# Mixture-of-experts feed-forward with a shared expert and conditioned low-rank output

A Trainium2 kernel in raw Bass, and a series of changes to it. Each change is traced through the code, then its result is given.

The kernel runs 31 units, each a shared-expert tile or a routed batch of gathered rows, in two or four steps of gate, up and down products. The tensor engine writes gate and up into the PSUM banks `G[j % 2]` and `U[j % 2]`; the scalar engine applies gelu into `g[j % 2]`, and the vector engine multiplies gelu by up. The product is split into `a_hi`, copied by the scalar engine, and `a_lo`, the remainder subtracted by the vector engine, both kept in rings of four buffers that `down` reads two steps later. Weights and inputs are split the same way, and `product` adds three of the four partial products. Each engine follows its own stream, and counting semaphores such as `gate_done`, `gelu_done`, `mul_done`, `ahi_done` and `alo_done`, indexed by a running step number `q`, order the streams.

## The inputs

The reference program's inputs, by name, type and shape:

~~~text
x: float32 [128, 32, 128]
cond_8: float32 [128, 8]
L0_cond_skill_gate: float32 [8, 128, 512]
L0_cond_skill_up: float32 [8, 128, 512]
L0_cond_skill_down: float32 [8, 512, 128]
L0_cond_shared_gate: float32 [128, 512]
L0_cond_shared_up: float32 [128, 512]
L0_cond_shared_down: float32 [512, 128]
L1_cond_W_base: float32 [128, 128]
L1_cond_b_base: float32 [128]
L1_cond_As: float32 [8, 16, 128]
L1_cond_Bs: float32 [8, 128, 16]
~~~

## The kernel

This version passes the check below. Parts that the changes do not touch are left out, as marked.

~~~python
from contextlib import ExitStack
import numpy as np
import concourse.bass as bass
from concourse import mybir
P = 128
B, S, H, I = 128, 32, 128, 512
E, K = 8, 2
R, LORA_SCALE = 16, 2.0
NUM_MOE_LAYERS = 12
T = 16
N = T * S
TILES = B // T
FULL = K * B // T
HALF = E - 1
UNITS = HALF + FULL
SLOTS = T * FULL + T // 2 * HALF
NB = I // P
FIRST = 2
LAST = TILES - FIRST
ALL = TILES + UNITS
MIXED = 2 * HALF
LATE = FIRST + MIXED
GU = 2 * I
WC = GU + NB * H
X_EARLY = 4
NC = 3
CH = WC // NC
C_TRI, C_ONE, C_STEP, C_TRI8, C_B, C_TILE, C_OWN, C_IOTA, C_ID, C_END = np.cumsum(
    [0, P, P, B // (T // 2), E * E, 1, UNITS, UNITS, SLOTS, P]).tolist()
C_EARLY = C_IOTA + E
# ... lines 31 to 49 left out
def moe_lora_kernel(nc, xT, cond, condT, skill_w, shared_w, lora_w, bias, const, outT):
    f32, f32r = mybir.dt.float32, mybir.dt.float32r
    i32, u32 = mybir.dt.int32, mybir.dt.uint32
    ALU, ACT, AX = mybir.AluOpType, mybir.ActivationFunctionType, mybir.AxisListType
    ENG = mybir.EngineType
    ds = bass.ds
    with ExitStack() as ctx:
        def sb(name, shape, dt=f32):
            return ctx.enter_context(nc.sbuf_tensor(name, shape, dt))
        def bank(name):
            return ctx.enter_context(nc.psum_tensor(name, [P, N], f32))
        def sem(name):
            return ctx.enter_context(nc.semaphore(name))
# ... lines 63 to 72 left out
        g = [sb(f"g{i}", [P, N]) for i in range(2)]
        a_hi = [sb(f"a_hi{j}", [P, N], f32r) for j in range(NB)]
        a_lo = [sb(f"a_lo{j}", [P, N], f32r) for j in range(NB)]
        lora_raw = sb("lora_raw", [P, 3 * P])
        lora_hi = sb("lora_hi", [P, 3 * P], f32r)
# ... lines 78 to 129 left out
        G = [bank("G0"), bank("G1")]
        U = [bank("U0"), bank("U1")]
        D = [bank("D0"), bank("D1")]
        HB, OB = bank("HB"), bank("OB")
# ... lines 134 to 137 left out
        raw_in = [sem("raw0_in"), sem("raw1_in")]
        negmax_ready, exp_done = sem("negmax_ready"), sem("exp_done")
        chosen_ready, counts_done = sem("chosen_ready"), sem("counts_done")
        rep_ready = sem("rep_ready")
        expert_ready, slots_ready = sem("expert_ready"), sem("slots_ready")
        tables_done, tables_ready = sem("tables_done"), sem("tables_ready")
        sh_hi_done, sh_lo_done = sem("sh_hi_done"), [sem(f"sh_lo{k}_done") for k in range(NC)]
        x_hi_done, x0_lo_done, x_lo_done = sem("x_hi_done"), sem("x0_lo_done"), sem("x_lo_done")
        lora_ready, lora_hi_done, lora_split = sem("lora_ready"), sem("lora_hi_done"), sem("lora_split")
        whi_done, gate_up_lo_done = sem("whi_done"), sem("gate_up_lo_done")
        full_down_lo_done, half_down_lo_done = sem("full_down_lo_done"), sem("half_down_lo_done")
        full_gathered, half_gathered = sem("full_gathered"), sem("half_gathered")
        gate_done, up_done, down_done = sem("gate_done"), sem("up_done"), sem("down_done")
        gelu_done, mul_done = sem("gelu_done"), sem("mul_done")
        ahi_done, alo_done = sem("ahi_done"), sem("alo_done")
        y_done = sem("y_done")
        pair_done, pairs_added = sem("pair_done"), sem("pairs_added")
        zhi_done, zlo_done = sem("zhi_done"), sem("zlo_done")
        h_done, hw_done = sem("h_done"), sem("hw_done")
        hhi_done, hlo_done = sem("hhi_done"), sem("hlo_done")
        o_done, out_ready = sem("o_done"), sem("out_ready")
        stored = [sem("stored0"), sem("stored1")]
        dve_step = sem("dve_step")
        block = ctx.enter_context(nc.Block())
        LORA_ORDER = [*range(FIRST, TILES - 1), 0, 1, TILES - 1]
        TAIL = {
            5: ((xg[0][:, 0, :], xg[0][:, 1, :]), G, (a_hi[2][:], a_lo[2][:])),
            6: ((xg[1][:, 0, :], xg[1][:, 1, :]), U, (a_hi[3][:], a_lo[3][:])),
            7: ((z_hi[1][:], z_lo[1][:]), (D[1], D[0]), (a_hi[0][:], a_lo[0][:])),
        }
        def cols(t, n=N):
            return ds(t * n, n)
        def rows(kind):
            return T // 2 if kind == "h" else T
        def steps_of(kind):
            return NB // 2 if kind == "h" else NB
        def first_step(v, kind):
            if kind == "h":
                return 3 * (v - FIRST) + NB * FIRST
            if kind == "m":
                return 3 * (v - FIRST - 1) + NB * FIRST + NB // 2
            if isinstance(v, int) and v < FIRST:
                return NB * v
            return NB * (v - LATE) + NB * FIRST + 3 * MIXED
        def number(v, kind):
            if kind == "f":
                return v - LATE + HALF + 1
            return half(v - FIRST) + 1
        def splits(kind):
            if kind == "h":
                return [(0, 1, 0), (1, 1, 1)]
            if kind == "m":
                return [(0, 0, 2), (1, 1, 0), (2, 1, 1), (3, 1, 2)]
            return [(0, 1, 0), (1, 1, 1), (2, 1, 2)]
        def first_slot(v, kind):
            if kind == "h":
                return (v - FIRST) * (T // 4) + FULL * T
            if kind == "m":
                return (v - FIRST - 1) * (T // 2)
            return (v - LATE + HALF) * T
        def half(r):
            return r // 2 if isinstance(r, int) else r >> 1
        @block.sync
        def _(sp):
            sp.dma_start(logits[:], cond).then_inc(cond_in, 16)
            def load_shared(k):
                c = slice(k * CH, (k + 1) * CH)
                sp.dma_start(w_raw[1][:, c], shared_w[:, c]).then_inc(shared_in[k], 16)
            sp.dma_start(const_sb[:, 0:C_EARLY], const[:, 0:C_EARLY]).then_inc(const_in, 16)
# ... lines 207 to 213 left out
            def fetch(v, par, before=None):
                e = sp.value_load(expert_i[0:1, ds(v - FIRST, 1)], min_val=0, max_val=E - 1)
                if before == "h":
                    sp.wait_ge(half_down_lo_done, number(v - 2, before))
                elif before is not None:
                    sp.wait_ge(full_down_lo_done, number(v - 2, before))
                sp.dma_start(w_raw[par][:], skill_w[ds(e, 1)].rearrange("e p c -> p (e c)")
                             ).then_inc(raw_in[par], 16)
# ... lines 222 to 237 left out
                fetch(v, 0, "f")
                fetch(v + 1, 1, "f")
            fetch(24, 0, "f")
            for n, t in enumerate(LORA_ORDER):
                sp.wait_ge(out_ready, n + 1)
                sp.dma_start(outT[:, t * N:(t + 1) * N], out_sb[n % 2]).then_inc(stored[n % 2], 16)
            sp.wait_ge(stored[0], 16 * (TILES // 2))
            sp.wait_ge(stored[1], 16 * (TILES // 2))
        @block.tensor
        def _(pe):
            def product(out, lhs, rhs, start, stop):
                pe.matmul(out, lhs[0], rhs[0], start=start, stop=False)
                pe.matmul(out, lhs[0], rhs[1], start=False, stop=False)
                return pe.matmul(out, lhs[1], rhs[0], start=False, stop=stop)
            def down(v, par, kind, ring, j, w):
                if j == 0:
                    if not (isinstance(v, int) and v < 2):
                        pe.wait_ge(y_done, v - 1)
                    if kind != "s":
                        pe.wait_ge(half_down_lo_done if kind == "h" else full_down_lo_done, number(v, kind))
                    elif isinstance(v, int) and v == 0:
                        pe.wait_ge(sh_lo_done[2], 1)
                    elif isinstance(v, int) and v == 1:
                        pe.wait_ge(tables_ready, 1)
                pe.wait_ge(alo_done, first_step(v, kind) + j + 1)
                blocks, n = NB // steps_of(kind), rows(kind) * S
                for i in range(blocks):
                    b = blocks * j + i
                    c = slice(GU + b * H, GU + (b + 1) * H)
                    a = (ring + j) % NB
                    last = product(D[par][:, 0:n], (w[0][:, c], w[1][:, c]),
                                   (a_hi[a][:, i * n:(i + 1) * n], a_lo[a][:, i * n:(i + 1) * n]),
                                   start=b == 0, stop=b == NB - 1)
                if b == NB - 1:
                    last.then_inc(down_done, 1)
            def unit(v, par, this, before, ring, t=None, buf=None, after_step=()):
                w = (sh_hi, sh_lo) if this == "s" else (w_hi[par], w_lo[par])
                w_before = (sh_hi, sh_lo) if before == "s" else (w_hi[1 - par], w_lo[1 - par])
                blocks, n = NB // steps_of(this), rows(this) * S
                if this != "s":
                    r = v - FIRST
                    x = xg_half if this == "h" else xg[buf]
                    rhs = (x[:, 0, :], x[:, 1, :])
                    pe.wait_ge(half_gathered if this == "h" else full_gathered, number(v, this))
                else:
                    rhs = tuple(x_hl[:, ds(t * T, T), k, :] for k in range(2))
                for j in range(steps_of(this)):
                    q = first_step(v, this) + j
                    first = isinstance(v, int) and q < 2
                    if blocks * j % 2 == 0 and this != "s":
                        pe.wait_ge(gate_up_lo_done, 2 * r + 1 + blocks * j // 2)
                    if j % 2 == 0 and isinstance(v, int) and v == 0:
                        pe.wait_ge(sh_lo_done[j // 2], 1)
                    if not first:
                        pe.wait_ge(gelu_done, q - 1)
                    for i in range(blocks):
                        c = 2 * (blocks * j + i) * P
                        last = product(G[j % 2][:, i * n:(i + 1) * n], (w[0][:, c:c + P], w[1][:, c:c + P]),
                                       rhs, True, True)
                    last.then_inc(gate_done, 1)
                    if not first:
                        pe.wait_ge(alo_done, q - 1)
                    for i in range(blocks):
                        c = 2 * (blocks * j + i) * P + P
                        last = product(U[j % 2][:, i * n:(i + 1) * n], (w[0][:, c:c + P], w[1][:, c:c + P]),
                                       rhs, True, True)
                    last.then_inc(up_done, 1)
                    if j >= 2:
                        down(v, par, this, ring, j - 2, w)
                    elif before is not None:
                        k = steps_of(before)
                        down(v - 1, 1 - par, before, (ring - k) % NB, k - 2 + j, w_before)
                    for k, f, args in after_step:
                        if k == j:
                            f(*args)
            lora = [(lora_hi[:, k * P:(k + 1) * P], lora_lo[:, k * P:(k + 1) * P]) for k in range(3)]
            def lora_in_products(n, z, banks, reused=False):
                pe.wait_ge(zlo_done, n + 1)
                if reused:
                    pe.wait_ge(hlo_done, n)
                    pe.wait_ge(out_ready, n)
                product(banks[0][:], lora[0], z, True, True).then_inc(h_done, 1)
                product(banks[1][:], lora[1], z, True, False)
            def lora_out_product(n, h, banks):
                pe.wait_ge(hlo_done, n + 1)
                product(banks[1][:], lora[2], h, False, True).then_inc(o_done, 1)
# ... lines 324 to 359 left out
            def lora_steps(v, par, start=False):
                n = v - 26
                steps = [(3, lora_in_products, (n, z_parts(par), (HB, OB), not start))]
                if not start:
                    steps.append((1, lora_out_product, (n - 1, (h_hi[:], h_lo[:]), (HB, OB))))
                return steps
            def z_parts(par):
                return z_hi[par][:], z_lo[par][:]
# ... lines 368 to 374 left out
            down(30, 0, "s", 2, 2, (sh_hi, sh_lo))
            pe.wait_ge(gelu_done, first_step(ALL, "s"))
            lora_in_products(5, *TAIL[5][0:2])
            down(30, 0, "s", 2, 3, (sh_hi, sh_lo))
# ... lines 379 to 385 left out
        def _(act):
# ... lines 387 to 390 left out
            def split_x(t):
                act.wait_ge(x0_in if t == 0 else x_in[t - 1], 16)
                act.activation(x_hl[:, t * T:(t + 1) * T, 0, :],
                               acc[:, t * N:(t + 1) * N].rearrange("p (b s) -> p b s", s=S), ACT.Copy
                               ).then_inc(x_hi_done, 1)
            for k in range(NC):
                act.wait_ge(shared_in[k], 16)
                c = slice(k * CH, (k + 1) * CH)
                act.activation(sh_hi[:, c], w_raw[1][:, c], ACT.Copy).then_inc(sh_hi_done, 1)
                if k == 0:
                    split_x(0)
            for t in range(1, X_EARLY):
                split_x(t)
            def split_weights(v, par, k):
                if k == 0:
                    act.wait_ge(raw_in[par], 16 * half(v - FIRST) + 16)
                c = slice(k * CH, (k + 1) * CH)
                act.activation(w_hi[par][:, c], w_raw[par][:, c], ACT.Copy).then_inc(whi_done, 1)
            def unit(v, par, this="s", ring=2, nxt=False, between=(), after_step=()):
                for j in range(steps_of(this)):
                    q = first_step(v, this) + j
                    first = isinstance(v, int) and q < 2
                    act.wait_ge(gate_done, q + 1)
                    if not first:
                        act.wait_ge(mul_done, q - 1)
                    act.activation(g[j % 2][:], G[j % 2][:], ACT.Gelu_apprx_tanh).then_inc(gelu_done, 1)
                    for k, on, chunk in splits(this) if nxt else ():
                        if k == j:
                            split_weights(v + on, (par + on) % 2, chunk)
                    for k, f, args in between:
                        if k == j:
                            f(*args)
                    act.wait_ge(mul_done, q + 1)
                    act.activation(a_hi[(ring + j) % NB][:], U[j % 2][:], ACT.Copy).then_inc(ahi_done, 1)
                    for k, f, args in after_step:
                        if k == j:
                            f(*args)
            def split_z(n, t, out, reused=False):
                if isinstance(t, int) and t < FIRST:
                    act.wait_ge(pairs_added, LAST + t)
                else:
                    act.wait_ge(y_done, t + UNITS + 1)
                if reused:
                    act.wait_ge(o_done, n - 1)
                act.activation(out, acc[:, cols(t)], ACT.Copy).then_inc(zhi_done, 1)
            def split_h(n, out, h_bank, reused=False):
                act.wait_ge(hw_done, n + 1)
                if reused:
                    act.wait_ge(o_done, n)
                act.activation(out, h_bank[:], ACT.Copy).then_inc(hhi_done, 1)
            def output(n, par, o_bank, reused=True):
                act.wait_ge(o_done, n + 1)
                if reused:
                    act.wait_ge(stored[par], 16 * half(n))
                act.activation(out_sb[par], o_bank[:], ACT.Identity, bias=bias_sb[:, 0:1], scale=1.0
                               ).then_inc(out_ready, 1)
            def lora_steps(v, par):
                n = v - 26
                between = []
                if n > 0:
                    between = [(0, split_h, (n - 1, h_hi[:], HB, n > 1)),
                               (2, output, (n - 1, 1 - par, OB, n > 2))]
                return dict(between=between,
                            after_step=[(1, split_z, (n, v - 24, z_hi[par][:], n > 1))])
            def tables():
                act.wait_ge(tables_done, 1)
                act.activation(slot_i[:], HB[0:1, 0:SLOTS], ACT.Copy, scale=float(2 * S))
                act.activation(pos_i[:].rearrange("p b k -> p k b"),
                               D[1][0:1, 0:K * B].rearrange("p (k b) -> p k b", k=K), ACT.Copy,
                               scale=float(S)).then_inc(tables_ready, 1)
            unit(0, 0, ring=0, between=[((t - X_EARLY) // 2, split_x, (t,)) for t in range(X_EARLY, TILES)] + [(2, tables, ())])
            unit(1, 1, ring=0, nxt=True)
            unit(2, 0, "h", ring=0, nxt=True)
            with act.Fori(3, 12, 4) as v:
                unit(v, 1, "m", ring=2, nxt=True)
                unit(v + 1, 0, "h", ring=2, nxt=True)
                unit(v + 2, 1, "m", ring=0, nxt=True)
                unit(v + 3, 0, "h", ring=0, nxt=True)
            unit(15, 1, "m", nxt=True)
            with act.Fori(16, 23, 2) as v:
# ... lines 471 to 473 left out
            def split_lora():
                act.wait_ge(lora_ready, 1)
                act.activation(lora_hi[:], lora_raw[:], ACT.Copy).then_inc(lora_hi_done, 1)
            unit(25, 1, between=[(0, split_lora, ())])
            act.wait_ge(bias_in, 16)
# ... lines 479 to 492 left out
        def _(dve):
            count = [0]
            def step(instruction):
                count[0] += 1
                instruction.then_inc(dve_step, 1)
                return count[0]
            def seen(n):
                dve.wait_ge(dve_step, n)
            dve.wait_ge(cond_in, 16)
            seen(step(dve.reduce_max(negmax[:, 0:1], logits[:], AX.X)))
            dve.tensor_scalar(negmax[:, 1:2], negmax[:, 0:1], -1.0, None, ALU.mult).then_inc(negmax_ready, 1)
            dve.wait_ge(exp_done, 1)
            seen(step(dve.reciprocal(expsum[:, 1:2], expsum[:, 0:1])))
            seen(step(dve.tensor_scalar(probs[:], expd[:], expsum[:, 1:2], None, ALU.mult)))
            seen(step(dve.max(top[:], probs[:])))
            found = step(dve.max_index(top_i[:], top[:], probs[:]))
# ... lines 509 to 518 left out
            seen(inverted)
            normal = step(dve.tensor_scalar(wn[:, 0, :], top[:, 0:K], topsum[:, 1:2], None, ALU.mult))
            seen(marked)
            dve.tensor_tensor(chosen[:], hot[:, 0, :], hot[:, 1, :], ALU.add).then_inc(chosen_ready, 1)
            seen(normal)
            scale = 1.0 / NUM_MOE_LAYERS
            partly = step(dve.tensor_scalar(wn[:, 1, :], wn[:, 0, :], 1.0 - scale, None, ALU.mult))
            def split_shared(k):
                dve.wait_ge(sh_hi_done, k + 1)
                c = slice(k * CH, (k + 1) * CH)
                dve.tensor_tensor(sh_lo[:, c], w_raw[1][:, c], sh_hi[:, c].bitcast(f32), ALU.subtract
                                  ).then_inc(sh_lo_done[k], 1)
            split_shared(0)
            dve.wait_ge(x_hi_done, 1)
            dve.tensor_tensor(x_hl[:, 0:T, 1, :], acc[:, 0:N].rearrange("p (b s) -> p b s", s=S),
                              x_hl[:, 0:T, 0, :].bitcast(f32), ALU.subtract).then_inc(x0_lo_done, 1)
            rank, length = HB[:, 0:E], HB[:, E:2 * E]
            tri = const_sb[:, C_TRI8:C_B].rearrange("p (e f) -> p e f", f=E)
# ... lines 537 to 540 left out
            seen(partly)
            mixed = step(dve.scalar_tensor_tensor(wn[:, 2, :], wn[:, 0, :], scale, wn[:, 1, :], ALU.mult, ALU.add))
            seen(compared)
            counted = step(dve.reduce_sum(counts[:], more[:].rearrange("p e (c k) -> p e c k", c=2), AX.X))
# ... lines 545 to 547 left out
            seen(counted)
            left = step(dve.tensor_tensor(odd[:], counts[:, :, 0], counts[:, :, 1], ALU.subtract))
            ranked = step(dve.scalar_tensor_tensor(rest[:], counts[:, :, 1], -float(T), rank, ALU.mult, ALU.add))
            seen(left)
            masked = step(dve.tensor_tensor(before[:, 0], tri, odd[:].unsqueeze(1).to_broadcast([P, E, E]), ALU.mult))
            seen(spread)
            dve.tensor_tensor(w_rep[:, 1], w_all, w_rep[:, 0].bitcast(f32), ALU.subtract).then_inc(rep_ready, 1)
            seen(masked)
            ordered = step(dve.reduce_sum(odd_before[:], before[:, 0], AX.X))
            seen(ordered)
            halved = step(dve.scalar_tensor_tensor(halves[:], odd_before[:], float(HALF), odd[:], ALU.is_lt, ALU.mult))
            far = step(dve.scalar_tensor_tensor(at_half[:], odd_before[:], -float(T // 2), rest[:], ALU.mult, ALU.add))
            seen(halved)
            filled = step(dve.tensor_tensor(fulls[:], counts[:, :, 0], halves[:], ALU.subtract))
            inside = step(dve.scalar_tensor_tensor(in_half[:], rest[:], 0.0, halves[:], ALU.is_ge, ALU.mult))
            seen(filled)
            masked = step(dve.tensor_tensor(before[:, 1], tri, fulls[:].unsqueeze(1).to_broadcast([P, E, E]), ALU.mult))
            seen(masked)
            seen(step(dve.reduce_sum(start[:], before[:, 1], AX.X)))
            near = step(dve.scalar_tensor_tensor(at_full[:], start[:], float(T), rank, ALU.mult, ALU.add))
            seen(near)
            seen(step(dve.scalar_tensor_tensor(apart[:], at_half[:], float(SLOTS - T // 2), at_full[:], ALU.add, ALU.subtract)))
            seen(step(dve.tensor_tensor(moved[:], in_half[:], apart[:], ALU.mult)))
            seen(step(dve.tensor_tensor(place[:], at_full[:], moved[:], ALU.add)))
            seen(step(dve.tensor_tensor(place_k[:], hot[:], place[:].unsqueeze(1).to_broadcast([P, K, E]), ALU.mult)))
            placed = step(dve.reduce_sum(pos[:], place_k[:], AX.X))
            seen(placed)
# ... lines 575 to 578 left out
            def experts():
# ... lines 580 to 582 left out
                    odd_before[0:1, :].unsqueeze(1).to_broadcast(tables), ALU.is_equal))
                named = step(dve.scalar_tensor_tensor(
                    owner[:], const_sb[0:1, C_IOTA:C_IOTA + E], float(1 - E), halves[0:1, :], ALU.add, ALU.mult))
                dve.tensor_tensor(
                    past[:, :, 0:E - 1], const_sb[0:1, C_TILE:C_OWN].unsqueeze(2).to_broadcast([1, UNITS, E - 1]),
                    start[0:1, 1:E].unsqueeze(1).to_broadcast([1, UNITS, E - 1]), ALU.is_ge)
                seen(named)
                seen(step(dve.tensor_tensor(
                    past[:, :, E - 1:], own[:], owner[:].unsqueeze(1).to_broadcast(tables), ALU.mult)))
                seen(step(dve.reduce_sum(expert_f[:], past[:], AX.X)))
                dve.tensor_copy(expert_i[:, 0:UNITS], expert_f[:]).then_inc(expert_ready, 1)
            def slot_weights():
                dve.wait_ge(tables_done, 1)
                return step(dve.tensor_copy(w_slot[:], OB[:, 0:SLOTS]))
            def split_weights(v, par, k):
                dve.wait_ge(whi_done, NC * (v - FIRST) + k + 1)
                c = slice(k * CH, (k + 1) * CH)
                dve.tensor_tensor(w_lo[par][:, c], w_raw[par][:, c], w_hi[par][:, c].bitcast(f32),
                                  ALU.subtract).then_inc(full_down_lo_done if k == 2 else gate_up_lo_done, 1)
            def unit(v, par, this="s", ring=2, between=(), after_step=()):
                for j in range(steps_of(this)):
                    q = first_step(v, this) + j
                    dve.wait_ge(gelu_done, q + 1)
                    dve.wait_ge(up_done, q + 1)
                    dve.tensor_tensor(U[j % 2][:], g[j % 2][:], U[j % 2][:], ALU.mult).then_inc(mul_done, 1)
                    for k, f, args in between:
                        if k == j:
                            f(*args)
                    dve.wait_ge(ahi_done, q + 1)
                    a = (ring + j) % NB
                    dve.tensor_tensor(a_lo[a][:], U[j % 2][:], a_hi[a][:].bitcast(f32), ALU.subtract
                                      ).then_inc(alo_done, 1)
                    for k, f, args in after_step:
                        if k == j:
                            f(*args)
            def finish_routed(v, par, kind):
                m, slot = rows(kind), first_slot(v, kind)
                dve.wait_ge(down_done, v + 1)
                dve.tensor_tensor(y[:, ds(slot * S, m * S)].rearrange("p (b s) -> p b s", s=S),
                                  D[par][:, 0:m * S].rearrange("p (b s) -> p b s", s=S),
                                  w_slot[:, ds(slot, m)].unsqueeze(2).to_broadcast([P, m, S]),
                                  ALU.mult).then_inc(y_done, 1)
            def finish_shared(v, par, t):
                dve.wait_ge(down_done, v + 1)
                if not (isinstance(v, int) and v < FIRST):
                    dve.wait_ge(pairs_added, TILES if t == TILES - 1 else t - FIRST + 1)
                dve.tensor_tensor(acc[:, cols(t)], D[par][:], acc[:, cols(t)], ALU.add).then_inc(y_done, 1)
            def split_z(n, t, out, z_high):
                dve.wait_ge(zhi_done, n + 1)
                dve.tensor_tensor(out, acc[:, cols(t)], z_high.bitcast(f32), ALU.subtract
                                  ).then_inc(zlo_done, 1)
            def weigh_h(n, t, h_bank):
                dve.wait_ge(h_done, n + 1)
                dve.tensor_tensor(h_bank[:].rearrange("p (b s) -> p b s", s=S),
                                  h_bank[:].rearrange("p (b s) -> p b s", s=S),
                                  cond_er[:, ds(t * T, T)].unsqueeze(2).to_broadcast([P, T, S]),
                                  ALU.mult).then_inc(hw_done, 1)
            def split_h(n, out, h_high, h_bank):
                dve.wait_ge(hhi_done, n + 1)
                dve.tensor_tensor(out, h_bank[:], h_high.bitcast(f32), ALU.subtract).then_inc(hlo_done, 1)
            def split_steps(v, par, this, nxt):
                return [(k, split_weights, (v + on, (par + on) % 2, chunk))
                        for k, on, chunk in splits(this) if not (nxt == "h" and on == 1 and chunk == 2)]
            def mixed(v, ring, nxt="h"):
                if nxt == "h" and isinstance(v, int) and v == 3:
                    two_before = (finish_shared, (1, 1, 1))
                else:
                    two_before = (finish_routed, (v - 2, 1, "m"))
                unit(v, 1, "m", ring, [(0, *two_before)] + split_steps(v, 1, "m", nxt) +
                     [(3, finish_routed, (v - 1, 0, "h"))])
            def half_unit(v, ring):
                unit(v, 0, "h", ring, split_steps(v, 0, "h", "m"))
            def full(v, par, before="f"):
                unit(v, par, "f", 2, split_steps(v, par, "f", "f") + [(3, finish_routed, (v - 1, 1 - par, before))])
            unit(0, 0, ring=0, between=[(0, experts, ()), (1, split_shared, (2,))])
            weighed = slot_weights()
            unit(1, 1, ring=0, between=split_steps(1, 1, "s", "h") + [(3, finish_shared, (0, 0, 0))])
            half_unit(2, 0)
            seen(weighed)
# ... lines 662 to 676 left out
            def base_product():
                dve.wait_ge(lora_in, 16)
                dve.tensor_tensor(lora_raw[:, P:2 * P], lora_raw[:, P:2 * P], const_sb[:, C_ID:C_END], ALU.add
                                  ).then_inc(lora_ready, 1)
            def scale_cond():
                dve.wait_ge(cond_er_in, 16 * R)
                dve.tensor_scalar(cond_er[:], cond_er[:], LORA_SCALE, None, ALU.mult).then_inc(dve_step, 1)
            unit(24, 0, "f", 2, [(1, finish_routed, (23, 1, "f")), (2, base_product, ()), (3, scale_cond, ())])
            scaled = count[0] + 1
            def split_lora():
                dve.wait_ge(lora_hi_done, 1)
                dve.tensor_tensor(lora_lo[:], lora_raw[:], lora_hi[:].bitcast(f32), ALU.subtract
                                  ).then_inc(lora_split, 1)
            unit(25, 1, between=[(1, finish_routed, (24, 0, "f")), (2, split_lora, ())])
            seen(scaled)
            def lora_steps(v, par):
                n, t = v - 26, v - 24
                before = [(0, split_h, (n - 1, h_lo[:], h_hi[:], HB))] if n > 0 else []
                return dict(
                    between=before + [(1, finish_shared, (v - 1, 1 - par, t)),
                                      (2, split_z, (n, t, z_lo[par][:], z_hi[par][:]))],
                    after_step=[(3, weigh_h, (n, t, HB))])
# ... lines 699 to 715 left out
        def _(pool):
# ... lines 717 to 719 left out
            pool.tensor_tensor(sh_lo[:, CH:2 * CH], w_raw[1][:, CH:2 * CH], sh_hi[:, CH:2 * CH].bitcast(f32),
                               ALU.subtract).then_inc(sh_lo_done[1], 1)
            pool.wait_ge(const_rest_in, 16)
            pool.tensor_copy(ident[:], const_sb[:, C_ID:C_END]).then_inc(rep_ready, 1)
            for t in range(1, TILES):
                pool.wait_ge(x_hi_done, t + 1)
                pool.tensor_tensor(x_hl[:, t * T:(t + 1) * T, 1, :],
                                   acc[:, t * N:(t + 1) * N].rearrange("p (b s) -> p b s", s=S),
                                   x_hl[:, t * T:(t + 1) * T, 0, :].bitcast(f32), ALU.subtract
                                   ).then_inc(x_lo_done, 1)
            pool.wait_ge(tables_ready, 1)
            pool.wait_ge(x0_lo_done, 1)
            pool.wait_ge(x_lo_done, TILES - 1)
            def gather(v, kind, buf=None, after=None, its="m"):
                if after is not None:
                    its = "h" if kind == "h" else its
                    pool.wait_ge(up_done, first_step(after, its) + steps_of(its))
                _, row = nc.values_load_multi_w_load_instructions(
                    slot_i[0:1, ds(first_slot(v, kind), rows(kind))], engines=[ENG.Pool],
                    min_val=0, max_val=(B - 1) * 2 * S,
                    skip_runtime_bounds_check_because="the slots hold 64 times a batch row's number")
                flat = x_hl[:].rearrange("p b k s -> p (b k s)")
                x = xg_half if kind == "h" else xg[buf]
                for i in range(rows(kind)):
                    last = pool.tensor_copy(x[:, :, i * S:(i + 1) * S],
                                            flat[:, ds(row[i], 2 * S)].rearrange("p (k s) -> p k s", s=S))
                last.then_inc(half_gathered if kind == "h" else full_gathered, 1)
            def split_down(v):
                c = slice(2 * CH, 3 * CH)
                pool.wait_ge(whi_done, NC * (v - FIRST) + NC)
                pool.wait_ge(gate_up_lo_done, 2 * (v - FIRST) + 2)
                pool.tensor_tensor(w_lo[0][:, c], w_raw[0][:, c], w_hi[0][:, c].bitcast(f32),
                                   ALU.subtract).then_inc(half_down_lo_done, 1)
            gather(2, "h")
            gather(3, "m", 0)
# ... lines 755 to 797 left out
_OUT = "out_dram"
def kernel(**inputs):
# ... lines 800 to 803 left out
    def packed(gate, up, down):
        lead = gate.shape[:-2]
        gate = gate.reshape(*lead, H, NB, 1, P)
        up = up.reshape(*lead, H, NB, 1, P)
        both = np.concatenate([gate, up], axis=-2).reshape(*lead, H, GU)
        down = np.moveaxis(down.reshape(*lead, NB, P, H), -3, -2).reshape(*lead, P, NB * H)
        return np.ascontiguousarray(np.concatenate([both, down], axis=-1))
# ... lines 811 to 825 left out
    aps = {n: nc.dram_tensor(n, v.shape, mybir.dt.from_np(v.dtype), kind="ExternalInput").ap()
           for n, v in arrays.items()}
    outT = nc.dram_tensor(_OUT, (H, B * S), mybir.dt.float32, kind="ExternalOutput").ap()
# ... lines 829 to 832 left out
~~~

## The check

Each version is built for the chip and then run in the instruction-level simulator with its race detector on. The run must end, and the outputs must be finite and agree with the reference within bounds. A version can fail by a data race (a PSUM bank conflict among them), a semaphore race, a deadlock, NaN or inf, wrong values, a read of memory that it has not written, or a refusal by the build. The simulator fills memory that was never written with NaN and refuses most reads of bytes that still belong to an earlier tile.

## Change 1, to the kernel above

~~~diff
--- before.py
+++ after.py
@@ -259,7 +259,7 @@
                         pe.wait_ge(sh_lo_done[2], 1)
                     elif isinstance(v, int) and v == 1:
                         pe.wait_ge(tables_ready, 1)
-                pe.wait_ge(alo_done, first_step(v, kind) + j + 1)
+                pe.wait_ge(alo_done, 2 * (first_step(v, kind) + j + 1))
                 blocks, n = NB // steps_of(kind), rows(kind) * S
                 for i in range(blocks):
                     b = blocks * j + i
@@ -412,7 +412,7 @@
                     first = isinstance(v, int) and q < 2
                     act.wait_ge(gate_done, q + 1)
                     if not first:
-                        act.wait_ge(mul_done, q - 1)
+                        act.wait_ge(alo_done, 2 * (q - 1))
                     act.activation(g[j % 2][:], G[j % 2][:], ACT.Gelu_apprx_tanh).then_inc(gelu_done, 1)
                     for k, on, chunk in splits(this) if nxt else ():
                         if k == j:
@@ -604,7 +604,7 @@
                     q = first_step(v, this) + j
                     dve.wait_ge(gelu_done, q + 1)
                     dve.wait_ge(up_done, q + 1)
-                    dve.tensor_tensor(U[j % 2][:], g[j % 2][:], U[j % 2][:], ALU.mult).then_inc(mul_done, 1)
+                    dve.tensor_tensor(g[j % 2][:], g[j % 2][:], U[j % 2][:], ALU.mult).then_inc(mul_done, 1)
                     for k, f, args in between:
                         if k == j:
                             f(*args)
~~~

The change writes the gated product into `g[j % 2]`, doubles the `alo_done` count in `down`, and makes the gelu wait on `alo_done` at `2 * (q - 1)`. Two things are to be checked: whether the copy into `a_hi` and the subtraction into `a_lo` read the buffer that holds the product, and whether the increments of `alo_done` per step reach the counts waited for.

The multiply now writes `g[j % 2][:]`, but `act.activation(a_hi[(ring + j) % NB][:], U[j % 2][:], ACT.Copy)` and the subtraction into `a_lo[a][:]` still read `U[j % 2]`. That bank holds the bare up product, so gelu would be missing from the split activations and the outputs would be wrong. This fault shows only when outputs are compared, which needs a run that ends.

`alo_done` is incremented once per step, by that subtraction. At q = 2 the gelu's wait asks for `2 * (q - 1)` = 2, which is steps 0 and 1, and the scalar engine has already issued the gelus and copies they need. At q = 3 it asks for 4. The fourth increment comes from step 3's subtraction, and the vector engine opens step 3 with `dve.wait_ge(gelu_done, q + 1)`, that is 4. The fourth gelu is the very one that is waiting.

With steps 0 to 2 done, `alo_done` is 3 and `gelu_done` is 3. The scalar and vector engines wait for each other, and the tensor engine's `down` with j = 1 also asks for 4. The run stops inside unit 0.

Verdict: it deadlocks.

Result: the version deadlocked.

~~~text
DeadlockException: Deadlock detected!
simulate(): machine quiescent with 13 timeline(s) still parked — deadlock:
  Core 0: ACT waits for DVE, DVE waits for ACT.
  The program has branches, so an instruction said to be still to come may never run.
  Core 0: ACT is stuck at I-1513 (Activation, kernel.py:416): alo_done (Sem150) is 3 and must be >= 4. DVE I-2186 (TensorTensor, kernel.py:613) would add 1, but comes 2 instructions after I-2183, where DVE is stuck; 78 more instructions would add to it.
  Core 0: DVE is stuck at I-2183 (EventSemaphore, just before kernel.py:607): gelu_done (Sem147) is 3 and must be >= 4. ACT I-1513 (Activation, kernel.py:416) would add 1, but ACT is stuck at it; 58 more instructions would add to it.
[cut]
~~~

## Change 2, to the kernel above

~~~diff
--- before.py
+++ after.py
@@ -159,6 +159,7 @@
         stored = [sem("stored0"), sem("stored1")]
         dve_step = sem("dve_step")
         block = ctx.enter_context(nc.Block())
+        HALVES = [slice(0, N // 2), slice(N // 2, N)]
         LORA_ORDER = [*range(FIRST, TILES - 1), 0, 1, TILES - 1]
         TAIL = {
             5: ((xg[0][:, 0, :], xg[0][:, 1, :]), G, (a_hi[2][:], a_lo[2][:])),
@@ -259,7 +260,7 @@
                         pe.wait_ge(sh_lo_done[2], 1)
                     elif isinstance(v, int) and v == 1:
                         pe.wait_ge(tables_ready, 1)
-                pe.wait_ge(alo_done, first_step(v, kind) + j + 1)
+                pe.wait_ge(alo_done, 2 * (first_step(v, kind) + j + 1))
                 blocks, n = NB // steps_of(kind), rows(kind) * S
                 for i in range(blocks):
                     b = blocks * j + i
@@ -296,7 +297,7 @@
                                        rhs, True, True)
                     last.then_inc(gate_done, 1)
                     if not first:
-                        pe.wait_ge(alo_done, q - 1)
+                        pe.wait_ge(mul_done, q - 1)
                     for i in range(blocks):
                         c = 2 * (blocks * j + i) * P + P
                         last = product(U[j % 2][:, i * n:(i + 1) * n], (w[0][:, c:c + P], w[1][:, c:c + P]),
@@ -421,7 +422,9 @@
                         if k == j:
                             f(*args)
                     act.wait_ge(mul_done, q + 1)
-                    act.activation(a_hi[(ring + j) % NB][:], U[j % 2][:], ACT.Copy).then_inc(ahi_done, 1)
+                    for c in HALVES:
+                        act.activation(a_hi[(ring + j) % NB][:, c], g[j % 2][:, c], ACT.Copy
+                                       ).then_inc(ahi_done, 1)
                     for k, f, args in after_step:
                         if k == j:
                             f(*args)
@@ -604,14 +607,15 @@
                     q = first_step(v, this) + j
                     dve.wait_ge(gelu_done, q + 1)
                     dve.wait_ge(up_done, q + 1)
-                    dve.tensor_tensor(U[j % 2][:], g[j % 2][:], U[j % 2][:], ALU.mult).then_inc(mul_done, 1)
+                    dve.tensor_tensor(g[j % 2][:], g[j % 2][:], U[j % 2][:], ALU.mult).then_inc(mul_done, 1)
                     for k, f, args in between:
                         if k == j:
                             f(*args)
-                    dve.wait_ge(ahi_done, q + 1)
                     a = (ring + j) % NB
-                    dve.tensor_tensor(a_lo[a][:], U[j % 2][:], a_hi[a][:].bitcast(f32), ALU.subtract
-                                      ).then_inc(alo_done, 1)
+                    for i, c in enumerate(HALVES):
+                        dve.wait_ge(ahi_done, 2 * q + 1 + i)
+                        dve.tensor_tensor(a_lo[a][:, c], g[j % 2][:, c], a_hi[a][:, c].bitcast(f32),
+                                          ALU.subtract).then_inc(alo_done, 1)
                     for k, f, args in after_step:
                         if k == j:
                             f(*args)
~~~

The change keeps the gated product in `g[j % 2]`, splits it into `a_hi` and `a_lo` by column halves, and frees `U[j % 2]` on `mul_done`. Two things are to be checked: whether both subtractions have read `g[j % 2]` before the gelu two steps later overwrites it, and whether every wait on `ahi_done` and `alo_done` matches two increments per step.

The gelu of step q rewrites `g[j % 2]` behind `mul_done` at q - 1, which names the multiply of step q - 2 and not the two subtractions after it. `first_step` is even for every kind, so these steps share a buffer. In step q - 1, however, the scalar engine has already passed `act.wait_ge(mul_done, q + 1)`, a count of q. That multiply stands behind both subtractions of step q - 2. The Trainium skill's PSUM page calls VectorE's queue strict FIFO and has an engine's increment fire when its instruction completes, and its VectorE page shows an op's last input consumed before the next op issues, so `g[j % 2]` has been read. The scalar copies are finished too, since the subtractions waited on `ahi_done`.

The `HALVES` loop gives `ahi_done` two increments per step, and `2 * q + 1 + i` is all earlier steps plus this step's halves up to half i. `alo_done` also gets two, and `down` asks for `2 * (first_step(v, kind) + j + 1)`, both halves through its own step. The wait before `U[j % 2]` now counts `mul_done`, one per step; the multiply of step q - 2 is that bank's last reader.

Verdict: it passes the check.

Result: the version passed the check.

## Change 3, on top of change 2

~~~diff
--- before.py
+++ after.py
@@ -413,7 +413,7 @@
                     first = isinstance(v, int) and q < 2
                     act.wait_ge(gate_done, q + 1)
                     if not first:
-                        act.wait_ge(mul_done, q - 1)
+                        act.wait_ge(alo_done, 2 * (q - 1))
                     act.activation(g[j % 2][:], G[j % 2][:], ACT.Gelu_apprx_tanh).then_inc(gelu_done, 1)
                     for k, on, chunk in splits(this) if nxt else ():
                         if k == j:
~~~

The change makes the scalar engine's gelu wait on `alo_done` at `2 * (q - 1)` in place of `mul_done` at `q - 1`. Two things are to be checked: whether that count stands for both half subtractions that read `g[j % 2]` two steps earlier, and whether the vector engine can reach it without anything the scalar engine issues after the waiting gelu.

In the version it starts from, each step issues two subtractions that read `g[j % 2][:, c]`, and each ends in `.then_inc(alo_done, 1)`. The count `2 * (q - 1)` is therefore both halves of steps 0 to q - 2: 2 at q = 2, 4 at q = 3. Only the vector engine adds to it, and the Trainium skill's PSUM page gives that engine a strict FIFO queue, so step q - 1 cannot fill the count early. Step q - 2 uses the same buffer, because `first_step` is even for every kind. Its subtractions waited on `ahi_done`, and the copies behind that waited on `mul_done`, so those accesses to `g[j % 2]` are covered as well.

Before the gelu of step q, the scalar engine has passed `act.wait_ge(mul_done, q + 1)` in step q - 1, a count of q. The multiply that gives it follows both subtractions of step q - 2 in the vector engine's stream. Whatever those subtractions waited for, `gelu_done`, `up_done` or a function in `between`, had already arrived. The new wait asks for nothing that lies behind it on the scalar engine.

Verdict: it passes the check.

Result: the version passed the check.
